# A change to a kernel

A Trainium2 kernel in raw Bass. Each change is traced through the code before it is run; then its result is given, and at the end why.

## The inputs

The reference program's inputs, by name, type and shape:

~~~text
x: float32 [4, 512, 128]
ctx_1024: float32 [4, 77, 128]
L0_xattn_Wq: float32 [128, 128]
L0_xattn_bq: float32 [128]
L0_xattn_Wk: float32 [128, 128]
L0_xattn_bk: float32 [128]
L0_xattn_Wv: float32 [128, 128]
L0_xattn_bv: float32 [128]
L0_xattn_Wo: float32 [128, 128]
L0_xattn_bo: float32 [128]
L0_ffn_w_router: float32 [8, 128]
L0_ffn_Wg: float32 [8, 256, 128]
L0_ffn_Wu: float32 [8, 256, 128]
L0_ffn_Wd: float32 [8, 128, 256]
L0_ffn_sg: float32 [256, 128]
L0_ffn_su: float32 [256, 128]
L0_ffn_sd: float32 [128, 256]
L1_attn_W_qkv: float32 [384, 128]
L1_xattn_ln_media_w: float32 [128]
L1_xattn_ln_media_b: float32 [128]
L1_xattn_ln_lat_w: float32 [128]
L1_xattn_ln_lat_b: float32 [128]
L1_xattn_Wq: float32 [128, 1024]
L1_xattn_bq: float32 [1024]
L1_xattn_Wkv: float32 [128, 2048]
L1_xattn_bkv: float32 [2048]
L1_xattn_Wout: float32 [1024, 128]
L1_xattn_bout: float32 [128]
L1_ffn_cn_w1: float32 [128, 128]
L1_ffn_cn_b1: float32 [128]
L1_ffn_cn_w2: float32 [128, 64]
L1_ffn_cn_b2: float32 [64]
L1_ffn_cn_w3: float32 [64, 32]
L1_ffn_cn_b3: float32 [32]
L1_ffn_cn_w4: float32 [32, 1]
L1_ffn_cn_b4: float32 [1]
L1_ffn_gc_w1: float32 [128, 64]
L1_ffn_gc_b1: float32 [64]
L1_ffn_gc_w2: float32 [64, 32]
L1_ffn_gc_b2: float32 [32]
L1_ffn_gc_w3: float32 [32, 1]
L1_ffn_gc_b3: float32 [1]
L1_ffn_adaptive_range: float32 [1]
~~~

## The kernel

This version passes the check below. Parts that the changes do not touch are left out, as marked.

~~~python
from contextlib import ExitStack
import concourse.bass as bass
from concourse import mybir
F32 = mybir.dt.float32
F32R = mybir.dt.float32r
U32 = mybir.dt.uint32
ACT = mybir.ActivationFunctionType
ALU = mybir.AluOpType
AX = mybir.AxisListType
P = 128
B, S, D = 4, 512, 128
NT = S // P
TILES = B * NT
CK = 77
NH = 16
DH = D // NH
DW = 64
INNER = NH * DW
NHP = NH // 2
PAIRS = B * NHP
KEYS = S + CK
KEYS_PAD = KEYS + 1
KB = (KEYS + P - 1) // P
E, HID = 8, 256
EXPERTS = E + 1
HB = HID // P
CYCLES = 3
LN_EPS = 1e-5
COS_EPS = 1e-8
L2_EPS = 1e-12
KSUM_EPS = 1e-6
LN_SCALE = 65536.0
SCALE_N = DH ** -0.5
SCALE_W = DW ** -0.5
D_NORMS = [("D", 0), ("D", 1), ("lat", 0), ("D", 2), ("lat", 1), ("D", 3), ("lat", 2), ("lat", 3)]
LN_KEYS = ([("A", b) for b in range(B)] + [("media", 0)] + [("B", b) for b in range(B)]
           + [("C", b) for b in range(B)] + D_NORMS
           + [("E", b) for b in range(B)] + [("F", b) for b in range(B)])
LN = {key: n for n, key in enumerate(LN_KEYS)}
# ... lines 40 to 57 left out
LAST_ROUTER = 3
BIAS_ROW = 5
D_INPUT, D_QKV, D_SUMS, D_NORMED = 1, 2, 3, 11
def early_batch(e_all, after):
    b, rest = divmod(e_all - after - EXPERTS + 1, EXPERTS)
    return b if rest == 0 and 0 <= b < B - 1 else None
# ... lines 64 to 104 left out
LA, LV = lane_a_tasks(), lane_v_tasks()
SLOTS = 2 * KB
STEPS = PAIRS
MAX_UNITS = {0: [0], 1: [1, 2], 2: [3, 4], 3: [5], 4: [6, 7], 5: [8, 9]}
# ... lines 109 to 123 left out
def splits(tasks, slot):
    now = [(key, 0) for key in tasks.get(slot, []) if key[0] in ("Q", "K", "Kt")]
    return ([(key, 1) for key in tasks.get(slot - 1, []) if key[0] in ("Q", "K")] + now
            + [(key, 1) for key, _ in now if key[0] == "Kt"])
PROLOGUE = ([("norm", 0), ("Q", 0), ("K", 0), ("Kt", 0), ("latT", 1), ("norm", 1), ("norm", 2), ("V", 0, 0), ("V", 0, 1),
# ... lines 129 to 131 left out
EPILOGUE = [("oT", PAIRS - 1), ("yE", B - 1)]
def proj_tasks():
    t = [key for key in PROLOGUE if key[0] not in ("max", "norm", "latT")]
    for p in range(STEPS):
        for slot in range(SLOTS):
            t += step_tasks(p).get(slot, [])
    return {key: n for n, key in enumerate(t + EPILOGUE)}
PJ = proj_tasks()
def decoder(nc, x, ctx, wq0, bq0, wk0, bk0, wv0, bv0, wo0, bo0, w_router, w_g, w_u, w_d, s_g, s_u, s_d, w_qkv,
# ... lines 141 to 143 left out
    with es:
        def sb(name, shape, dt=F32):
            return es.enter_context(nc.sbuf_tensor(name, shape, dt))
        def sem(name):
            return es.enter_context(nc.semaphore(name))
        X_EVEN = sb("X_EVEN", [P, TILES, D])
        x_odd_at = nc.sbuf_base
        X_ODD = sb("X_ODD", [P, TILES, D])
        XS = {"0": X_EVEN, "A": X_ODD, "B": X_EVEN, "C": X_ODD, "D": X_EVEN, "E": X_ODD}
        xt_at = nc.sbuf_base
        XT = sb("XT", [P, B, S])
        Y = sb("Y", [P, B, NT, D])
        big_at = nc.sbuf_base
        BIG = sb("BIG", [P, 6656])
        reg_at = nc.sbuf_base
        REG = sb("REG", [P, 6400])
# ... lines 160 to 162 left out
        MEDT = sb("MEDT", [P, B, KEYS_PAD - S])
# ... lines 164 to 171 left out
        hmask = sb("hmask", [P, NH])
# ... lines 173 to 177 left out
        b0s = sb("b0s", [P, 3])
# ... lines 179 to 186 left out
        bv0b = sb("bv0b", [P, P])
# ... lines 188 to 193 left out
        rn = sb("rn", [P, TILES])
# ... lines 195 to 214 left out
        QA = [[sb(f"QA{r}{h}", [P, S], F32R) for h in range(2)] for r in range(3)]
        KA = [[sb(f"KA{r}{h}", [P, KEYS_PAD], F32R) for h in range(2)] for r in range(3)]
        QB = [[sb(f"QB{r}{h}", [P, S], F32R) for h in range(2)] for r in range(3)]
# ... lines 218 to 224 left out
        VXA = sb("VXA", [P, 2, KB, NH, DW + 1])
        NW = HB * EXPERTS * D
        vflat = VXA[:].rearrange("p a j h d -> p (a j h d)")
        up_weights = vflat[:, 0:2 * NW].rearrange("p (a k d) -> p a k d", a=2, d=P)
        wgT, wuT, wdT = (vflat[:, NW * n:NW * n + NW].rearrange("p (k d) -> p k d", d=P) for n in range(3))
        def over(name, at, shape):
            return nc.alloc_sbuf_tensor_at(name, shape, F32R, offset=at)
        UPHI = over("UPHI", reg_at, [P, 2, EXPERTS * HB, P])
        UPLO = over("UPLO", vxa_at, [P, 2, EXPERTS * HB, P])
        XHI = over("XHI", reg_at + 4 * (6400 - 2 * S), [P, 2, S])
        XLO = over("XLO", xt_at, [P, B, S])
        WQHI, WQLO = over("WQHI", big_at + 4 * 5184, [P, INNER]), over("WQLO", wq1_at, [P, INNER])
        MEDHI, MEDLO = over("MEDHI", big_at + 4 * 6208, [P, B, KEYS_PAD - S]), over("MEDLO", medt_at, [P, B, KEYS_PAD - S])
        WKVHI, WKVLO = over("WKVHI", big_at + 4 * 3072, [P, 2 * INNER]), over("WKVLO", reg_at + 4 * (6400 - 2 * INNER), [P, 2 * INNER])
        LATHI, LATLO = over("LATHI", x_odd_at, [P, B, S]), over("LATLO", xt_at, [P, B, S])
        DG = Y[:].rearrange("p b t d -> p b (t d)")
        RBv = BIG[:, 0:2048].rearrange("p (b n) -> p b n", b=B)
        EX = BIG[:, 2048:6144].rearrange("p (r t n) -> p r t n", r=2, t=NT)
        GX = REG[:, 0:1024].rearrange("p (r n) -> p r n", r=2)
        SM = BIG[:, 0:2 * NH * CK].rearrange("p (r n) -> p r n", r=2)
        PT0 = BIG[0:CK, 2560:2560 + 2 * NH * P].rearrange("p (r h n) -> p r h n", r=2, h=NH)
        QT0 = vflat[:, 3 * NW:3 * NW + 2048].rearrange("p (b n) -> p b n", b=B)
        ctxT, k0T = (vflat[:, 3 * NW + n:3 * NW + n + B * CK].rearrange("p (b k) -> p b k", b=B) for n in (2048, 2048 + B * CK))
        ctxn = vflat[0:CK, 3 * NW + 2048 + 2 * B * CK:3 * NW + 2048 + 2 * B * CK + B * D].rearrange("p (b d) -> p b d", b=B)
        KBD = REG[:, 0:B * NH * CK].rearrange("p (b h k) -> p b h k", b=B, h=NH)
        bv1b = BIG[:, 5120:5120 + NHP * P].rearrange("p (c n) -> p c n", c=NHP)
        C0, C0T = Y, XT
        SG = BIG[:, 0:2048].rearrange("p (r n) -> p r n", r=4)
        HX = BIG[:, 2048:5120].rearrange("p (r k n) -> p r k n", r=3, k=HB)
        QD = X_EVEN[:].rearrange("p (b t) n -> p b t n", b=B)
        KD = Y
        VXv = vflat[:, 3 * NW:3 * NW + B * NT * (D + 1)].rearrange("p (b t n) -> p b t n", b=B, t=NT)
        SQ = vflat[:, 3 * NW + B * NT * (D + 1):3 * NW + B * NT * (D + 1) + 2 * NT * D].rearrange("p (a t n) -> p a t n", a=2, t=NT)
        NSQ = 2 * NT * NH
        sums_at = 3 * NW + B * NT * (D + 1) + 2 * NT * D
        SSQ = [vflat[:, sums_at + NSQ * b:sums_at + NSQ * b + NSQ] for b in range(B - 1)] + [BIG[:, 6520:6520 + NSQ]]
        KVB = BIG[:, 4096:4096 + B * (D + NH)].rearrange("p (b n) -> p b n", b=B)
        QTD = XT
        LAT, LATT = Y, XT
        PX = BIG[:, 0:2048].rearrange("p (r n) -> p r n", r=4)
        CT = BIG[:, 2048:2048 + 2 * NT * P].rearrange("p (r t n) -> p r t n", r=2, t=NT)
        OT = REG[:, 0:NHP * S].rearrange("p (c n) -> p c n", c=NHP)
        wkv1s = REG[:, 6400 - 2 * INNER:6400]
        FS = XT
        H1 = BIG[:, 0:2048].rearrange("p (b n) -> p b n", b=B)
        H2 = BIG[:, 2048:4096].rearrange("p (b n) -> p b n", b=B)
        H3 = BIG[:, 4096:6144].rearrange("p (b n) -> p b n", b=B)
        TH = REG[:, 0:2048].rearrange("p (b n) -> p b n", b=B)
        CP = REG[:, 2048:4096].rearrange("p (b n) -> p b n", b=B)
        PS = es.enter_context(nc.psum_tensor("PS", [P, 8, 512], F32))
        def bank_a(n):
            return PS[:, 4 + n % 2, :]
        def bank_v(n):
            return PS[:, 6 + n % 2, :]
        x_in = [sem(f"x_in{b}") for b in range(B)]
        ctx_in, w0_in, moe_in, qkv_in, perc_in, cn_in, wkv_in = (sem(n) for n in ("ctx_in", "w0_in", "moe_in", "qkv_in", "perc_in", "cn_in", "wkv_in"))
        consts = sem("consts")
        a_full, a_free, v_full, v_free = (sem(n) for n in ("a_full", "a_free", "v_full", "v_free"))
        var_ready, rstd_ready, x_ready = sem("var_ready"), sem("rstd_ready"), sem("x_ready")
        dve_seq, act_seq = sem("dve_seq"), sem("act_seq")
        sq_ready, ss_ready, rn_ready, diag_ready = (sem(n) for n in ("sq_ready", "ss_ready", "rn_ready", "diag_ready"))
        dots_ready, sim_ready, exp_ready = sem("dots_ready"), sem("sim_ready"), sem("exp_ready")
        xr_ready = sem("xr_ready")
        wide_hi, wide_lo, lathi_ready, latlo_ready, med_ready = (sem(n) for n in ("wide_hi", "wide_lo", "lathi_ready", "latlo_ready", "med_ready"))
        uphi_ready, uplo_ready, xhi_ready, xlo_ready = (sem(n) for n in ("uphi_ready", "uplo_ready", "xhi_ready", "xlo_ready"))
        kbd_ready, kbd_more, bv1_ready, bvb_ready = (sem(n) for n in ("kbd_ready", "kbd_more", "bv1_ready", "bvb_ready"))
        s0_ready, s0_sub, p0_ready, pv0_full, pv0_free = (sem(n) for n in ("s0_ready", "s0_sub", "p0_ready", "pv0_full", "pv0_free"))
        dl_ready, th_ready = sem("dl_ready"), sem("th_ready")
        g_ready, u_ready, silu_ready, h_ready = (sem(n) for n in ("g_ready", "u_ready", "silu_ready", "h_ready"))
        vx_ones, sqq_ready, ssq_ready, lnorm_ready, pow_ready, qkn_ready, spe_ready, sp_ready, kvb_ready = (
            sem(n) for n in ("vx_ones", "sqq_ready", "ssq_ready", "lnorm_ready", "pow_ready", "qkn_ready", "spe_ready", "sp_ready", "kvb_ready"))
        pj_full, pj_free, hi_ready, lo_ready = (sem(n) for n in ("pj_full", "pj_free", "hi_ready", "lo_ready"))
        mu_full, mu_free, cm_ready = (sem(n) for n in ("mu_full", "mu_free", "cm_ready"))
        c_in = [sem(f"c_in{r}") for r in range(3)]
        sw_ready, pw_ready, pv_ready, on_ready = (sem(n) for n in ("sw_ready", "pw_ready", "pv_ready", "on_ready"))
        gs_ready, coef_ready, state_ready, out_sem = (sem(n) for n in ("gs_ready", "coef_ready", "state_ready", "out_sem"))
        block = es.enter_context(nc.Block())
        N_W0, N_MOE, N_QKV, N_PERC, N_CN = 16 * 8, 16 * 6, 16 * 2, 16 * 10, 16 * 15
        WIDE = ([(wq1s[:, 512 * n:512 * n + 512], WQHI[:, 512 * n:512 * n + 512], WQLO[:, 512 * n:512 * n + 512]) for n in range(2)]
                + [(MEDT[:], MEDHI[:], MEDLO[:])]
                + [(wkv1s[:, 512 * n:512 * n + 512], WKVHI[:, 512 * n:512 * n + 512], WKVLO[:, 512 * n:512 * n + 512]) for n in range(4)])
        N_CONST = 19
        N_POOL = 22
        N_E_OPERANDS = 20
        def xtile(k, b):
            return XS[k][:, NT * b:NT * b + NT, :]
        @block.sync
        def _(sp):
# ... lines 313 to 315 left out
            for dst, src in ((wq0s, wq0), (wk0s, wk0), (wv0s, wv0), (wo0s, wo0)):
                sp.dma_start(dst[:], src).then_inc(w0_in, 16)
            for n, src in enumerate((bq0, bk0, bv0)):
                sp.dma_start(b0s[:, n:n + 1], src.rearrange("(p a) -> p a", a=1)).then_inc(w0_in, 16)
            sp.dma_start(bo0s[:], bo0.partition_broadcast(P)).then_inc(w0_in, 16)
            ne = HB * E * P
            for dst, src, shared in ((wgT, w_g, s_g), (wuT, w_u, s_u), (wdT, w_d, s_d)):
# ... lines 323 to 361 left out
        def _(pool):
# ... lines 363 to 367 left out
            for w in (cn2, cn3, cn4):
                pool.memset(w[:], 0.0).then_inc(consts, 1)
            pool.memset(hmask[:], 1.0).then_inc(consts, 1)
            pool.memset(twist[:], 0.0).then_inc(consts, 1)
            pool.memset(v0x[:], 1.0).then_inc(consts, 1)
# ... lines 373 to 385 left out
            setup = [0]
            def settled(ins):
                setup[0] += 1
                ins.then_inc(bvb_ready, 1)
                pool.wait_ge(bvb_ready, setup[0])
            def last_layers():
                pool.wait_ge(cn_in, N_CN)
                settled(pool.tensor_copy(cn4[0:32, :], w4col[:, 0:1].broadcast_to([32, P])))
                settled(pool.tensor_copy(gn3[:], w4col[:, 1:2].broadcast_to([32, P])))
            def rstd(key):
                n = LN[key]
                rows = CK if key[0] == "media" else P
                pool.wait_ge(var_ready, n + 1)
                pool.tensor_tensor(rs[0:rows, n, :], ve[0:rows, n, :], half_neg[0:rows, 0:NT], ALU.pow).then_inc(rstd_ready, 1)
            for b in range(B):
                pool.wait_ge(ss_ready, b + 1)
                pool.tensor_tensor(rn[:, NT * b:NT * b + NT], ss[:, NT * b:NT * b + NT], half_neg[:, 0:NT], ALU.pow).then_inc(rn_ready, 1)
            pool.wait_ge(w0_in, N_W0)
            settled(pool.tensor_copy(bv0b[:], b0s[:, 2:3].broadcast_to([P, P])))
            for r in range(3):
                for h in range(2):
                    lo = DW * (1 - h)
                    settled(pool.memset(QB[r][h][lo:lo + DW, :].bitcast(F32), 0.0))
                    settled(pool.memset(KBt[r][h][lo:lo + DW, :].bitcast(F32), 0.0))
            for r in range(3):
                for h in range(2):
                    lo = DW * (1 - h)
                    settled(pool.memset(KBt[r][h][lo:lo + 1, :].bitcast(F32), 1.0))
            for b in range(B):
                rstd(("A", b))
            rstd(("media", 0))
            pool.wait_ge(v_free, LV["k0",] + 1)
            for b in range(1, B):
                pool.tensor_tensor(KBD[:, b], k0T[:, b, :].unsqueeze(1).broadcast_to([P, NH, CK]),
                                   hmask[:].unsqueeze(2).broadcast_to([P, NH, CK]), ALU.mult).then_inc(kbd_more, 1)
            pool.wait_ge(v_free, LV["cb0",] + 1)
            def residual0(b):
                pool.wait_ge(a_full, LA["xT", "B", b] + 1)
                pool.tensor_tensor(xtile("A", b), xtile("A", b), CB0[:].unsqueeze(1).broadcast_to([P, NT, D]), ALU.add).then_inc(xr_ready, 1)
            for b in range(B - 1):
                residual0(b)
            def split_x(b):
                pool.wait_ge(xhi_ready, b + 1)
                pool.wait_ge(v_full, LV["router", b] + 1)
                pool.tensor_tensor(XLO[:, b, :], XT[:, b, :], XHI[:, b % 2, :].bitcast(F32), ALU.subtract).then_inc(xlo_ready, 1)
            def split_w(e):
                pool.wait_ge(uphi_ready, e + 1)
                blocks = slice(HB * e, HB * e + HB)
                pool.tensor_tensor(UPLO[:, :, blocks, :], up_weights[:, :, blocks, :], UPHI[:, :, blocks, :].bitcast(F32),
                                   ALU.subtract).then_inc(uplo_ready, 1)
            def split_wide(n):
                whole, lead, rest = WIDE[n]
                pool.wait_ge(wide_hi, n + 1)
                pool.tensor_tensor(rest, whole, lead.bitcast(F32), ALU.subtract).then_inc(wide_lo, 1)
            def split_lat(b):
                pool.wait_ge(lathi_ready, b + 1)
                pool.tensor_tensor(LATLO[:, b, :], LATT[:, b, :], LATHI[:, b, :].bitcast(F32), ALU.subtract).then_inc(latlo_ready, 1)
# ... lines 443 to 452 left out
            def invert(b):
                pool.wait_ge(ssq_ready, b + 1)
                pool.tensor_tensor(SSQ[b], SSQ[b], half_neg[:, 0:1].broadcast_to([P, NSQ]), ALU.pow).then_inc(pow_ready, 1)
            pool.memset(VXv[:, :, :, D:D + 1], 1.0).then_inc(vx_ones, 1)
            for b in range(B):
# ... lines 458 to 465 left out
            for key in D_NORMS:
# ... lines 467 to 471 left out
                if key == ("D", 3):
                    pool.wait_ge(v_full, LV["kv", B - 1] + 1)
                    settled(pool.memset(VXA[:, :, :, :, DW:DW + 1], 1.0))
                    split_wide(5)
# ... lines 476 to 478 left out
            for b in range(2, B):
                split_lat(b)
            pool.wait_ge(v_free, LV["cb1",] + 1)
            for b in range(B):
                pool.wait_ge(x_ready, LN["lat", b] + 1)
                pool.tensor_tensor(xtile("D", b), xtile("D", b), CB1[:].unsqueeze(1).broadcast_to([P, NT, D]), ALU.add).then_inc(xr_ready, 1)
            last_layers()
            for p in range(STEPS):
# ... lines 487 to 492 left out
        def _(act):
            def evac(key, dst, rows=P, cols=512, func=ACT.Copy, shape=None, **kw):
                n = LA[key]
                act.wait_ge(a_full, n + 1)
                src = bank_a(n)[0:rows, 0:cols]
                if shape:
                    src = src.rearrange(shape[0], **shape[1])
                act.activation(dst, src, func, **kw).then_inc(a_free, 1)
            act.wait_ge(consts, N_CONST)
            for b in range(B):
# ... lines 503 to 509 left out
            for b in range(B):
# ... lines 511 to 513 left out
                for j in range(NT):
                    act.wait_ge(sim_ready, NT * b + j + 1)
                    act.activation(EX[:, b % 2, j, :], EX[:, b % 2, j, :], ACT.Exp,
                                   accum_out=rsum[:, NT * b + j:NT * b + j + 1]).then_inc(exp_ready, 1)
            def input0(b):
                evac(("xT", "B", b), XT[:, b, :])
            def queries0(b):
                evac(("qT0", b), QT0[:, b, :], func=ACT.Identity, bias=b0s[:, 0:1])
            def exp0(tt):
                act.wait_ge(s0_sub, tt + 1)
                act.activation(SM[:, tt % 2, :], SM[:, tt % 2, :], ACT.Exp, scale=SCALE_N).then_inc(p0_ready, 1)
            def exp_top(b):
                act.wait_ge(dl_ready, b + 1)
                act.activation(th0[:, b, :], dl[:, b, :], ACT.Exp).then_inc(th_ready, 1)
            input0(0)
            def split_x(b):
                act.wait_ge(a_free, LA["xT", "C", b] + 1)
                if b >= 2:
                    act.wait_ge(u_ready, HB * EXPERTS * (b - 1))
                act.activation(XHI[:, b % 2, :], XT[:, b, :], ACT.Copy).then_inc(xhi_ready, 1)
            queries0(0)
            exp0(0)
            for tt in range(TILES):
# ... lines 537 to 542 left out
                for kind, b in between0(tt):
# ... lines 544 to 549 left out
                    elif kind == "media":
                        act.wait_ge(perc_in, N_PERC)
                        evac(("mediaT",), MEDT[:, :, 0:CK], cols=B * CK, shape=("p (b k) -> p b k", {"k": CK}),
                             func=ACT.Identity, scale=lnw[:, 0:1], bias=lnw[:, 1:2])
                        act.wait_ge(a_free, LA["mediaT",] + 1)
                        act.activation(MEDT[:, :, CK:CK + 1], MEDT[:, :, CK - 1:CK], ACT.Copy).then_inc(med_ready, 1)
                    elif kind == "xC":
# ... lines 557 to 569 left out
            def qkv(b):
                for t in range(NT):
                    n = LA["qkv", b, t]
                    act.wait_ge(a_full, n + 1)
                    act.activation(QD[:, b, t, :], bank_a(n)[:, 0:D], ACT.Copy)
                    act.activation(KD[:, b, t, :], bank_a(n)[:, D:2 * D], ACT.Copy)
                    act.activation(VXv[:, b, t, 0:D], bank_a(n)[:, 2 * D:3 * D], ACT.Copy).then_inc(a_free, 1)
                act.wait_ge(a_free, LA["qkv", b, NT - 1] + 1)
                if b:
                    act.wait_ge(ssq_ready, b)
                act.activation(SQ[:, 0], QD[:, b], ACT.Square).then_inc(sqq_ready, 1)
                act.activation(SQ[:, 1], KD[:, b], ACT.Square).then_inc(sqq_ready, 1)
            def split_wide(n):
                act.activation(WIDE[n][1], WIDE[n][0], ACT.Copy).then_inc(wide_hi, 1)
            for n in range(B * EXPERTS * HB):
# ... lines 585 to 598 left out
                if n == HB * EXPERTS + 2:
                    act.wait_ge(v_full, LV["cb1",] + 1)
                    act.wait_ge(med_ready, 1)
                    for m in range(3):
# ... lines 603 to 608 left out
            def soft_exp(b):
                act.wait_ge(qkn_ready, b + 1)
                act.activation(QD[:, b], QD[:, b], ACT.Exp).then_inc(spe_ready, 1)
                act.activation(KD[:, b], KD[:, b], ACT.Exp).then_inc(spe_ready, 1)
            def soft_ln(b):
                act.wait_ge(spe_ready, 2 * b + 2)
                act.activation(QD[:, b], QD[:, b], ACT.Ln, bias=ones[:, 0:1])
                act.activation(KD[:, b], KD[:, b], ACT.Ln, bias=ones[:, 0:1]).then_inc(sp_ready, 1)
            def latents(b):
                evac(("latT", b), LATT[:, b, :], func=ACT.Identity, scale=lnw[:, 2:3], bias=lnw[:, 3:4])
                act.wait_ge(a_free, LA["latT", b] + 1)
                act.activation(LATHI[:, b, :], LATT[:, b, :], ACT.Copy).then_inc(lathi_ready, 1)
            for b in range(B - 1):
# ... lines 622 to 637 left out
            evac(("qT", last), QTD[:, last, :])
            act.wait_ge(v_full, LV["oD", B - 1, 1] + 1)
            act.wait_ge(wkv_in, 16)
            for n in range(3, 7):
                split_wide(n)
            def hi(key, h):
# ... lines 644 to 656 left out
                for dst in dsts:
                    act.activation(dst, PS[own, 6 + n % 2, 0:width], ACT.Identity, bias=bias).then_inc(hi_ready, 1)
            for key in PROLOGUE:
                if key[0] in ("Q", "K", "Kt"):
# ... lines 661 to 664 left out
            for p in range(STEPS):
                tasks = step_tasks(p)
                for slot in range(SLOTS):
# ... lines 668 to 671 left out
                    if g >= 4:
                        act.wait_ge(pv_ready, g - 3)
                    act.activation(PX[0:rows, g % 4, :], PS[0:rows, g % 2, :], ACT.Exp, scale=SCALE_W).then_inc(pw_ready, 1)
                    for key, h in splits(tasks, slot):
                        hi(key, h)
# ... lines 677 to 694 left out
        def _(dve):
            count = [0]
            def link(ins):
                count[0] += 1
                ins.then_inc(dve_seq, 1)
                dve.wait_ge(dve_seq, count[0])
            def norm_stats(key, src, rows=P):
                n = LN[key]
                for t in range(NT):
                    ins = dve.bn_stats(out=st[0:rows, n % 2, t, :], in_=src[0:rows, t, :])
                link(ins)
                for t in range(NT):
                    ins = dve.bn_aggr(out=mv[0:rows, n, t, :], in_=st[0:rows, n % 2, t, :])
                link(ins)
                dve.tensor_scalar_add(ve[0:rows, n, :], mv[0:rows, n, :, 1], LN_EPS).then_inc(var_ready, 1)
            def norm_apply(key, src, dst, rows=P):
                n = LN[key]
                dve.wait_ge(rstd_ready, n + 1)
                for t in range(NT):
                    ins = dve.tensor_scalar(dst[0:rows, t, :], src[0:rows, t, :], mv[0:rows, n, t, 0:1], rs[0:rows, n, t:t + 1],
                                            ALU.subtract, ALU.mult)
                ins.then_inc(x_ready, 1)
            def norm(key, src, dst, rows=P):
                norm_stats(key, src, rows)
                norm_apply(key, src, dst, rows)
            dve.wait_ge(consts, N_CONST)
            dve.tensor_copy(iota[:], topi[:, 0, 0, :])
            link(dve.tensor_scalar_mul(hmask_s[:], hmask[:], SCALE_N))
            for b in range(B):
                dve.wait_ge(sq_ready, NT * (b + 1))
                cols = slice(NT * b, NT * b + NT)
                dve.tensor_scalar_max(ss[:, cols], ss[:, cols], 1e-37).then_inc(ss_ready, 1)
            for b in range(B):
                dve.wait_ge(rn_ready, b + 1)
                dve.tensor_tensor(DG[:, b, :].rearrange("p (t n) -> p t n", t=NT), ident[:].unsqueeze(1).broadcast_to([P, NT, P]),
                                  rn[:, NT * b:NT * b + NT].unsqueeze(2).broadcast_to([P, NT, P]), ALU.mult).then_inc(diag_ready, 1)
            def sims(b):
                for j in range(NT):
                    n = NT * b + j
                    dve.wait_ge(a_free, LA["rb", b] + 1)
                    link(dve.tensor_scalar(GX[:, n % 2, :], RBv[:, b, :], rn[:, n:n + 1], 1.0 / COS_EPS, ALU.mult, ALU.min))
                    dve.wait_ge(dots_ready, n + 1)
                    dve.wait_ge(sq_ready, TILES)
                    if b >= 2:
                        dve.wait_ge(v_full, LV["oA", b - 2] + 1)
                    dve.tensor_tensor(EX[:, b % 2, j, :], PS[:, j, :], GX[:, n % 2, :], ALU.mult).then_inc(sim_ready, 1)
            def out_a(b):
                n = LV["oA", b]
                cols = slice(NT * b, NT * b + NT)
                dve.wait_ge(exp_ready, NT * (b + 1))
                link(dve.reciprocal(rinv[:, cols], rsum[:, cols]))
                dve.wait_ge(v_full, n + 1)
                for t in range(NT):
                    ins = dve.scalar_tensor_tensor(Y[:, b, t, :], bank_v(n)[:, P * t:P * t + P], rinv[:, NT * b + t:NT * b + t + 1],
                                                   XS["0"][:, NT * b + t, :], ALU.mult, ALU.add)
                ins.then_inc(v_free, 1)
                dve.wait_ge(v_free, n + 1)
                link(dve.tensor_tensor(Y[:, b], Y[:, b], xtile("0", b), ALU.add))
                norm_stats(("A", b), Y[:, b])
            sims(0)
            def context0():
                n = LV["k0",]
                dve.wait_ge(v_full, n + 1)
                dve.wait_ge(w0_in, N_W0)
                dve.tensor_scalar_add(k0T[:].rearrange("p b k -> p (b k)"), bank_v(n)[:, 0:B * CK], b0s[:, 1:2]).then_inc(v_free, 1)
                dve.wait_ge(v_free, n + 1)
                dve.tensor_tensor(KBD[:, 0], k0T[:, 0, :].unsqueeze(1).broadcast_to([P, NH, CK]),
                                  hmask[:].unsqueeze(2).broadcast_to([P, NH, CK]), ALU.mult).then_inc(kbd_ready, 1)
                n = LV["v0",]
                dve.wait_ge(v_full, n + 1)
                dve.tensor_copy(v0x[:, :, :, 0:DH], bank_v(n)[0:CK, :].rearrange("p (b h d) -> p b h d", b=B, h=NH)).then_inc(v_free, 1)
                n = LV["cb0",]
                dve.wait_ge(v_full, n + 1)
                dve.tensor_tensor(CB0[:], bank_v(n)[:, 0:D], bo0s[:], ALU.add).then_inc(v_free, 1)
            for b in range(B):
                if b + 1 < B:
                    sims(b + 1)
                if b:
                    norm_apply(("A", b - 1), Y[:, b - 1], xtile("A", b - 1))
# ... lines 774 to 778 left out
            norm_apply(("A", B - 1), Y[:, B - 1], xtile("A", B - 1))
            norm_apply(("media", 0), ctx_sb, ctxn, rows=CK)
            def max_sub(tt):
# ... lines 782 to 787 left out
                if tt >= 2:
                    dve.wait_ge(v_full, LV["pT", tt - 2, 3] + 1)
                    dve.wait_ge(a_full, LA["pT", tt - 2, 2] + 1)
                sm = SM[:, r, :].rearrange("p (h k) -> p h k", k=CK)
                dve.tensor_tensor(sm[:, 0:12, :].rearrange("p (a h) k -> p a h k", a=2), wide,
# ... lines 793 to 795 left out
            def y_b(b):
                n = LV["yB", b]
                dve.wait_ge(v_full, n + 1)
                dve.wait_ge(xr_ready, b + 1)
                dve.tensor_tensor(Y[:, b], bank_v(n).rearrange("p (t d) -> p t d", t=NT), xtile("A", b), ALU.add).then_inc(v_free, 1)
                dve.wait_ge(v_free, n + 1)
                norm_stats(("B", b), Y[:, b])
            def divide0(tt):
                b, t = divmod(tt, NT)
                dve.wait_ge(pv0_full, tt + 1)
                o = PS[:, 3, 0:NH * (DH + 1)].rearrange("p (h d) -> p h d", h=NH)
                link(dve.reciprocal(r0[:, tt % 2, :], o[:, :, DH]))
                dve.tensor_tensor(C0[:, b, t, :].rearrange("p (h d) -> p h d", h=NH), o[:, :, 0:DH],
                                  r0[:, tt % 2, :].unsqueeze(2).broadcast_to([P, NH, DH]), ALU.mult).then_inc(pv0_free, 1)
            def route(b):
                n = LV["router", b]
                dve.wait_ge(v_full, n + 1)
                dve.tensor_copy(lg[:, b].rearrange("p t e -> p (t e)"), bank_v(n)[:, 0:NT * E]).then_inc(v_free, 1)
                dve.wait_ge(v_free, n + 1)
                for t in range(NT):
                    ins = dve.max(top[:, b, t, :], lg[:, b, t, :])
                link(ins)
                dve.tensor_tensor(dl[:, b, :], top[:, b, :, 1], top[:, b, :, 0], ALU.subtract).then_inc(dl_ready, 1)
                for t in range(NT):
                    ins = dve.max_index(topi[:, b, t, :], top[:, b, t, :], lg[:, b, t, :])
                link(ins)
                link(dve.tensor_copy(topf[:, b], topi[:, b, :, 0:2]))
# ... lines 823 to 836 left out
            for tt in range(TILES):
# ... lines 838 to 841 left out
                for g in (1, 3):
                    n = LV["pT", tt, g]
                    dve.wait_ge(v_full, n + 1)
                    dve.tensor_copy(PT0[:, tt % 2, 4 * g:4 * g + 4, :].rearrange("p h n -> p (h n)"), bank_v(n)[0:CK, :]).then_inc(v_free, 1)
                if tt:
                    divide0(tt - 1)
                if tt % NT == 3 and tt > NT:
                    norm_apply(("B", tt // NT - 1), Y[:, tt // NT - 1], xtile("B", tt // NT - 1))
# ... lines 850 to 858 left out
            def gate(n):
                e_all, k = divmod(n, HB)
                dve.wait_ge(silu_ready, n + 1)
                dve.wait_ge(u_ready, n + 1)
                if e_all >= 3:
                    dve.wait_ge(v_full, LV["down", (e_all - 3) // EXPERTS, (e_all - 3) % EXPERTS] + 1)
                dve.tensor_tensor(HX[:, e_all % 3, k, :], PS[:, 2 + n % 2, :], SG[:, n % 4, :], ALU.mult).then_inc(h_ready, 1)
            def sum_squares(b):
                dve.wait_ge(sqq_ready, 2 * b + 2)
                link(dve.tensor_reduce(SSQ[b], SQ.rearrange("p a t (h d) -> p (a t h) d", d=DH), AX.X, ALU.add))
                dve.tensor_scalar_max(SSQ[b], SSQ[b], L2_EPS ** 2).then_inc(ssq_ready, 1)
            def scale_qk(b):
                if b < B - 1:
                    dve.wait_ge(pow_ready, b + 1)
                else:
                    dve.wait_ge(lnorm_ready, 1)
                for a, x in enumerate((QD, KD)):
                    x = x[:, b].rearrange("p t (h d) -> p (t h) d", d=DH)
                    ins = dve.tensor_tensor(x, x, SSQ[b][:, NT * NH * a:NT * NH * (a + 1)].unsqueeze(2).broadcast_to([P, NT * NH, DH]), ALU.mult)
                ins.then_inc(qkn_ready, 1)
# ... lines 879 to 909 left out
                    norm_apply(("B", B - 1), Y[:, B - 1], xtile("B", B - 1))
# ... lines 911 to 920 left out
            def gather_kv(b):
                n = LV["kv", b]
                dve.wait_ge(v_full, n + 1)
                kv = bank_v(n)
                dve.tensor_tensor(KVB[:, b, 0:D].rearrange("p (h d) -> p h d", h=NH), kv[:, 0:D].rearrange("p (h d) -> p h d", h=NH),
                                  hmask_s[:].unsqueeze(2).broadcast_to([P, NH, DH]), ALU.mult)
                dve.tensor_scalar_add(kse[:, b:b + 1], kv[:, D:D + 1], KSUM_EPS).then_inc(v_free, 1)
                dve.wait_ge(v_free, n + 1)
                dve.tensor_scalar_mul(KVB[:, b, D:D + NH], hmask[:], kse[:, b:b + 1]).then_inc(kvb_ready, 1)
# ... lines 930 to 943 left out
            def apply_d(key):
                kind, b = key
                if kind == "D":
                    norm_apply(key, Y[:, b], xtile("D", b))
                else:
                    norm_apply(key, xtile("D", b), LAT[:, b])
# ... lines 950 to 1001 left out
            def value(key):
                _, b, u = key
                n = PJ[key]
                j, half = divmod(u, 2)
                rows = min(P, KEYS - P * j)
                if b == 0 and u == 0:
                    dve.wait_ge(bvb_ready, N_E_OPERANDS)
                dve.wait_ge(pj_full, n + 1)
                dve.tensor_copy(VXA[0:rows, b % 2, j, 8 * half:8 * half + 8, 0:DW],
                                PS[0:rows, 6 + n % 2, :].rearrange("p (h d) -> p h d", h=8)).then_inc(pj_free, 1)
            def c_rows(key):
                p = key[1]
                n = PJ[key]
                dve.wait_ge(pj_full, n + 1)
                if p >= 2:
                    dve.wait_ge(c_in[(p - 2) % 3], 32 * ((p - 2) // 3 + 1))
                dve.tensor_scalar_mul(crow[:, p % 2, :], PS[0:2 * NT, 6 + n % 2, 0:P], -1.0).then_inc(pj_free, 1)
# ... lines 1019 to 1033 left out
            def maxima(p, u):
                h, m = divmod(u, 5)
                g = 10 * p + u
                dve.wait_ge(mu_full, g + 1)
                if m < NT:
                    dve.tensor_reduce(mxm[:, p % 2, h, m:m + 1], PS[:, 2 + g % 2, :], AX.X, ALU.max).then_inc(mu_free, 1)
                else:
                    dve.tensor_reduce(mxt[:, p % 2, h, :], PS[:, 2 + g % 2, 0:NT * (KEYS_PAD - S)].rearrange("p (t k) -> p t k", t=NT),
                                      AX.X, ALU.max).then_inc(mu_free, 1)
                    dve.wait_ge(mu_free, g + 1)
                    dve.tensor_tensor(cmx[:, p % 2, h, :], mxm[:, p % 2, h, :], mxt[:, p % 2, h, :], ALU.max).then_inc(cm_ready, 1)
            def head_out(head):
                p, h = divmod(head, 2)
                b = p // NHP
                o = PS[:, 4 + head % 2, 0:NT * (DW + 1)].rearrange("p (t d) -> p t d", t=NT)
                dve.wait_ge(pv_ready, KB * (head + 1))
                link(dve.reciprocal(rden[:, head % 2, :], o[:, :, DW]))
                if p >= 2:
                    dve.wait_ge(pj_full, PJ["oT", p - 2] + 1)
                dve.tensor_tensor(CT[:, p % 2, :, DW * h:DW * h + DW], o[:, :, 0:DW],
                                  rden[:, head % 2, :].unsqueeze(2).broadcast_to([P, NT, DW]), ALU.mult).then_inc(on_ready, 1)
# ... lines 1055 to 1103 left out
            def back(b):
                n = LV["back", b]
                dve.wait_ge(v_full, n + 1)
                dve.tensor_tensor(Y[:, b], bank_v(n).rearrange("p (t d) -> p t d", t=NT), xtile("E", b), ALU.add).then_inc(v_free, 1)
                dve.wait_ge(v_free, n + 1)
                norm_stats(("F", b), Y[:, b])
                if b:
                    norm_apply(("F", b - 1), Y[:, b - 1], xtile("0", b - 1))
# ... lines 1112 to 1126 left out
        def _(pe):
            def lane_a(key, emit):
                n = LA[key]
                if n >= 2:
                    pe.wait_ge(a_free, n - 1)
                emit(bank_a(n)).then_inc(a_full, 1)
            def lane_v(key, emit):
                n = LV[key]
                if n >= 2:
                    pe.wait_ge(v_free, n - 1)
                emit(bank_v(n)).then_inc(v_full, 1)
            def mm(dst, lhsT, rhs, start=True, stop=True, **kw):
                return pe.matmul(dst, lhsT, rhs, start=start, stop=stop, **kw)
            def product(dst, a_hi, a_lo, b_hi, b_lo):
                mm(dst, a_hi, b_hi, stop=False)
                mm(dst, a_hi, b_lo, start=False, stop=False)
                return mm(dst, a_lo, b_hi, start=False)
            def transposes(srcs, rows=P):
                def emit(bank):
                    for n, src in enumerate(srcs):
                        ins = pe.transpose(bank[0:src.shape[1], rows * n:rows * n + rows], src, ident[0:rows, 0:rows])
                    return ins
                return emit
            def tiles_of(x3):
                return [x3[:, t, :] for t in range(NT)]
# ... lines 1152 to 1155 left out
            def dots(b):
                pe.wait_ge(diag_ready, b + 1)
                lane_a(("rb", b), lambda bank: mm(bank, ones[:], DG[:, b, :]))
                pe.wait_ge(a_free, LA["xT", "A", b] + 1)
                for j in range(NT):
                    if b:
                        pe.wait_ge(sim_ready, NT * (b - 1) + j + 1)
                    mm(PS[:, j, :], XT[:, b, P * j:P * j + P], XT[:, b, :]).then_inc(dots_ready, 1)
            def out_a(b):
                pe.wait_ge(exp_ready, NT * (b + 1))
                def emit(bank):
                    for i in range(NT):
                        for j in range(NT):
                            ins = mm(bank[:, P * i:P * i + P], EX[:, b % 2, j, P * i:P * i + P], XS["0"][:, NT * b + j, :],
                                     start=j == 0, stop=j == NT - 1)
                    return ins
                lane_v(("oA", b), emit)
            def context0():
                pe.wait_ge(ctx_in, 16)
                lane_a(("ctxT",), transposes([ctx_sb[:, b, :] for b in range(B)], rows=CK))
                pe.wait_ge(a_free, LA["ctxT",] + 1)
                pe.wait_ge(w0_in, N_W0)
                lane_v(("k0",), lambda bank: mm(bank[:, 0:B * CK], wk0s[:], ctxT[:].rearrange("p b k -> p (b k)")))
                def v0(bank):
                    for b in range(B):
                        ins = mm(bank[0:CK, D * b:D * b + D], ctxT[:, b, :], wv0s[:])
                    return ins
# ... lines 1183 to 1192 left out
            def input0(b):
                pe.wait_ge(x_ready, LN["A", b] + 1)
                lane_a(("xT", "B", b), transposes(tiles_of(xtile("A", b))))
            def queries0(b):
                pe.wait_ge(a_free, LA["xT", "B", b] + 1)
                lane_a(("qT0", b), lambda bank: mm(bank, wq0s[:], XT[:, b, :]))
            def input_c(b):
                pe.wait_ge(x_ready, LN["B", b] + 1)
                lane_a(("xT", "C", b), transposes(tiles_of(xtile("B", b))))
            def route(b):
                pe.wait_ge(a_free, LA["xT", "C", b] + 1)
                pe.wait_ge(qkv_in, N_QKV)
                def router(bank):
                    for t in range(NT):
                        ins = mm(bank[:, E * t:E * t + E], XT[:, b, P * t:P * t + P], wrT[:])
                    return ins
                lane_v(("router", b), router)
            def scores0(tt):
                b, t = divmod(tt, NT)
                pe.wait_ge(a_free, LA["qT0", b] + 1)
                if b == 0:
                    pe.wait_ge(kbd_ready, 1)
                else:
                    pe.wait_ge(kbd_more, b)
                if tt:
                    pe.wait_ge(s0_sub, tt)
                for n, (h0, hn) in enumerate(((0, 6), (6, 6), (12, 4))):
                    ins = mm(PS[:, n, 0:hn * CK], QT0[:, b, P * t:P * t + P], KBD[:, b, h0:h0 + hn, :].rearrange("p h k -> p (h k)"))
                ins.then_inc(s0_ready, 1)
            def turn0(tt):
                pe.wait_ge(p0_ready, tt + 1)
                sm = SM[:, tt % 2, :].rearrange("p (h k) -> p h k", k=CK)
                for g in range(4):
                    lane = lane_a if g % 2 == 0 else lane_v
                    lane(("pT", tt, g), transposes([sm[:, 4 * g + i, :] for i in range(4)]))
            def weigh0(tt):
                b = tt // NT
                pe.wait_ge(a_free, LA["pT", tt, 2] + 1)
                pe.wait_ge(v_free, LV["pT", tt, 3] + 1)
                if tt:
                    pe.wait_ge(pv0_free, tt)
                for h in range(NH):
                    ins = mm(PS[:, 3, (DH + 1) * h:(DH + 1) * (h + 1)], PT0[:, tt % 2, h, :], v0x[:, b, h, :])
                ins.then_inc(pv0_full, 1)
            def c_t(b):
                pe.wait_ge(pv0_free, NT * b + NT)
                lane_a(("cT", b), transposes([C0[:, b, t, :] for t in range(NT)]))
            def y_b(b):
                pe.wait_ge(a_free, LA["cT", b] + 1)
                def emit(bank):
                    for t in range(NT):
                        ins = mm(bank[:, P * t:P * t + P], C0T[:, b, P * t:P * t + P], wo0s[:])
                    return ins
                lane_v(("yB", b), emit)
# ... lines 1247 to 1249 left out
            for tt in range(TILES):
# ... lines 1251 to 1255 left out
                for kind, b in between0(tt):
                    if kind == "cT":
                        c_t(b)
                    elif kind == "x":
                        input0(b)
                    elif kind == "q":
                        queries0(b)
                    elif kind == "y":
                        y_b(b)
                    elif kind == "media":
                        pe.wait_ge(x_ready, LN["media", 0] + 1)
                        lane_a(("mediaT",), transposes([ctxn[:, b, :] for b in range(B)], rows=CK))
                    elif kind == "xC":
                        input_c(b)
                    elif kind == "route":
                        route(b)
            input_c(B - 2)
            weigh0(TILES - 1)
            c_t(B - 1)
            pe.wait_ge(moe_in, N_MOE)
            def up(e_all):
                b, e = divmod(e_all, EXPERTS)
                if b == 0:
                    pe.wait_ge(uplo_ready, e + 1)
                if e == 0:
                    pe.wait_ge(xlo_ready, b + 1)
                parts = XHI[:, b % 2, :], XLO[:, b, :]
                for k in range(HB):
                    n = HB * e_all + k
                    if n >= 2:
                        pe.wait_ge(silu_ready, n - 1)
                    product(PS[:, n % 2, :], UPHI[:, 0, HB * e + k, :], UPLO[:, 0, HB * e + k, :], *parts).then_inc(g_ready, 1)
                    if n >= 2:
                        pe.wait_ge(h_ready, n - 1)
                    product(PS[:, 2 + n % 2, :], UPHI[:, 1, HB * e + k, :], UPLO[:, 1, HB * e + k, :], *parts).then_inc(u_ready, 1)
            def down(e_all):
                b, e = divmod(e_all, EXPERTS)
                pe.wait_ge(h_ready, HB * (e_all + 1))
                def emit(bank):
                    for t in range(NT):
                        for k in range(HB):
                            ins = mm(bank[:, P * t:P * t + P], HX[:, e_all % 3, k, P * t:P * t + P], wdT[:, HB * e + k, :],
                                     start=k == 0, stop=k == HB - 1)
                    return ins
                lane_v(("down", b, e), emit)
            def bias_row():
                pe.wait_ge(bv1_ready, 1)
                pe.wait_ge(perc_in, N_PERC)
                def emit(bank):
                    for c in range(NHP):
                        ins = mm(bank[:, 0:D], bv1b[:, c, :], wout1s[:, c, :], start=c == 0, stop=c == NHP - 1)
                    return ins
                lane_v(("cb1",), emit)
            def input_d(b):
                pe.wait_ge(x_ready, LN["C", b] + 1)
                lane_a(("xT", "D", b), transposes(tiles_of(xtile("C", b))))
            def qkv(b):
                pe.wait_ge(a_free, LA["xT", "D", b] + 1)
                pe.wait_ge(vx_ones, 1)
                for t in range(NT):
                    lane_a(("qkv", b, t), lambda bank: mm(bank[:, 0:3 * D], XT[:, b, P * t:P * t + P], wqkvT[:].rearrange("p k n -> p (k n)")))
            pe.wait_ge(s0_sub, TILES)
            up(0)
            y_b(B - 1)
# ... lines 1320 to 1333 left out
            def keys_values(b):
                pe.wait_ge(sp_ready, b + 1)
                lane_a(("qT", b), transposes([QD[:, b, t, :] for t in range(NT)]))
                def kv(bank):
                    for t in range(NT):
                        ins = mm(bank[:, 0:D + 1], KD[:, b, t, :], VXv[:, b, t, :], start=t == 0, stop=t == NT - 1)
                    return ins
                lane_v(("kv", b), kv)
            def latents(b):
                pe.wait_ge(x_ready, LN["lat", b] + 1)
                lane_a(("latT", b), transposes(tiles_of(LAT[:, b])))
            def output_d(b):
                pe.wait_ge(a_free, LA["qT", b] + 1)
                pe.wait_ge(kvb_ready, b + 1)
                for h in range(2):
                    def emit(bank):
                        for t in range(2):
                            tt = 2 * h + t
                            ins = mm(bank[:, (D + NH) * t:(D + NH) * (t + 1)], QTD[:, b, P * tt:P * tt + P], KVB[:, b, :])
                        return ins
                    lane_v(("oD", b, h), emit)
# ... lines 1355 to 1364 left out
            output_d(3)
            pe.wait_ge(v_free, LV["oD", B - 1, 1] + 1)
            pe.wait_ge(silu_ready, B * EXPERTS * HB)
            pe.wait_ge(wide_lo, 5)
            def s_wide(p, slot):
# ... lines 1370 to 1372 left out
                if g == 0:
                    pe.wait_ge(bvb_ready, N_E_OPERANDS)
                    pe.wait_ge(a_free, LA["latT", B - 1] + 1)
                if slot == 0:
                    pe.wait_ge(c_in[r], 32 * (p // 3 + 1))
# ... lines 1378 to 1397 left out
            def max_unit(p, u):
# ... lines 1399 to 1405 left out
                if m < NT:
                    mm(PS[:, 2 + g % 2, :], QA[r][h][:, P * m:P * m + P], KA[r][h][:, 0:S]).then_inc(mu_full, 1)
                else:
                    w = KEYS_PAD - S
# ... lines 1410 to 1483 left out
            def back(b):
                pe.wait_ge(state_ready, B * (CYCLES - 1) + b + 1)
                lane_v(("back", b), transposes([FS[:, b, P * t:P * t + P] for t in range(NT)]))
# ... lines 1487 to 1507 left out
_INS = ["x", "ctx_1024", "L0_xattn_Wq", "L0_xattn_bq", "L0_xattn_Wk", "L0_xattn_bk", "L0_xattn_Wv", "L0_xattn_bv",
# ... lines 1509 to 1514 left out
def kernel(**inputs):
# ... lines 1516 to 1520 left out
    def blocks(w):
        return w.reshape(-1, P, w.shape[-1]).transpose(1, 0, 2)
# ... lines 1523 to 1531 left out
    for name in _INS:
# ... lines 1533 to 1535 left out
        args.append(nc.dram_tensor(f"in_{name}", a.shape, mybir.dt.from_np(a.dtype), kind="ExternalInput").ap())
    args.append(nc.dram_tensor("out", (B, S, D), F32, kind="ExternalOutput").ap())
# ... lines 1538 to 1541 left out
~~~

## The check

Each version is built for the chip and then run in the instruction-level simulator with its race detector on. The run must end, and the outputs must be finite and agree with the reference within bounds. A version can fail by a data race, a semaphore race, a deadlock, NaN or inf, wrong values, a read of memory that it has not written, or a refusal by the build. The simulator fills memory that was never written with NaN and refuses most reads of bytes that still belong to an earlier tile.

## Change 1, to the kernel above

~~~diff
--- before.py
+++ after.py
@@ -240,7 +240,7 @@
         DG = Y[:].rearrange("p b t d -> p b (t d)")
         RBv = BIG[:, 0:2048].rearrange("p (b n) -> p b n", b=B)
         EX = BIG[:, 2048:6144].rearrange("p (r t n) -> p r t n", r=2, t=NT)
-        GX = REG[:, 0:1024].rearrange("p (r n) -> p r n", r=2)
+        GX = REG[:, 0:1536].rearrange("p (r n) -> p r n", r=3)
         SM = BIG[:, 0:2 * NH * CK].rearrange("p (r n) -> p r n", r=2)
         PT0 = BIG[0:CK, 2560:2560 + 2 * NH * P].rearrange("p (r h n) -> p r h n", r=2, h=NH)
         QT0 = vflat[:, 3 * NW:3 * NW + 2048].rearrange("p (b n) -> p b n", b=B)
@@ -283,6 +283,7 @@
         var_ready, rstd_ready, x_ready = sem("var_ready"), sem("rstd_ready"), sem("x_ready")
         dve_seq, act_seq = sem("dve_seq"), sem("act_seq")
         sq_ready, ss_ready, rn_ready, diag_ready = (sem(n) for n in ("sq_ready", "ss_ready", "rn_ready", "diag_ready"))
+        gx_ready = sem("gx_ready")
         dots_ready, sim_ready, exp_ready = sem("dots_ready"), sem("sim_ready"), sem("exp_ready")
         xr_ready = sem("xr_ready")
         wide_hi, wide_lo, lathi_ready, latlo_ready, med_ready = (sem(n) for n in ("wide_hi", "wide_lo", "lathi_ready", "latlo_ready", "med_ready"))
@@ -400,8 +401,26 @@
             for b in range(B):
                 pool.wait_ge(ss_ready, b + 1)
                 pool.tensor_tensor(rn[:, NT * b:NT * b + NT], ss[:, NT * b:NT * b + NT], half_neg[:, 0:NT], ALU.pow).then_inc(rn_ready, 1)
-            pool.wait_ge(w0_in, N_W0)
-            settled(pool.tensor_copy(bv0b[:], b0s[:, 2:3].broadcast_to([P, P])))
+            for b in range(B):
+                for j in range(NT):
+                    n = NT * b + j
+                    if j == 0:
+                        pool.wait_ge(a_free, LA["rb", b] + 1)
+                    if n >= 3:
+                        pool.wait_ge(sim_ready, n - 2)
+                    pool.tensor_scalar(GX[:, n % 3, :], RBv[:, b, :], rn[:, n:n + 1], 1.0 / COS_EPS, ALU.mult, ALU.min).then_inc(gx_ready, 1)
+                if b < 2:
+                    rstd(("A", b))
+                if b == 0:
+                    pool.wait_ge(w0_in, N_W0)
+                    settled(pool.tensor_copy(bv0b[:], b0s[:, 2:3].broadcast_to([P, P])))
+            for b in range(2, B):
+                rstd(("A", b))
+            rstd(("media", 0))
+            pool.wait_ge(v_free, LV["k0",] + 1)
+            for b in range(1, B):
+                pool.tensor_tensor(KBD[:, b], k0T[:, b, :].unsqueeze(1).broadcast_to([P, NH, CK]),
+                                   hmask[:].unsqueeze(2).broadcast_to([P, NH, CK]), ALU.mult).then_inc(kbd_more, 1)
             for r in range(3):
                 for h in range(2):
                     lo = DW * (1 - h)
@@ -411,13 +430,6 @@
                 for h in range(2):
                     lo = DW * (1 - h)
                     settled(pool.memset(KBt[r][h][lo:lo + 1, :].bitcast(F32), 1.0))
-            for b in range(B):
-                rstd(("A", b))
-            rstd(("media", 0))
-            pool.wait_ge(v_free, LV["k0",] + 1)
-            for b in range(1, B):
-                pool.tensor_tensor(KBD[:, b], k0T[:, b, :].unsqueeze(1).broadcast_to([P, NH, CK]),
-                                   hmask[:].unsqueeze(2).broadcast_to([P, NH, CK]), ALU.mult).then_inc(kbd_more, 1)
             pool.wait_ge(v_free, LV["cb0",] + 1)
             def residual0(b):
                 pool.wait_ge(a_full, LA["xT", "B", b] + 1)
@@ -731,13 +743,12 @@
             def sims(b):
                 for j in range(NT):
                     n = NT * b + j
-                    dve.wait_ge(a_free, LA["rb", b] + 1)
-                    link(dve.tensor_scalar(GX[:, n % 2, :], RBv[:, b, :], rn[:, n:n + 1], 1.0 / COS_EPS, ALU.mult, ALU.min))
+                    dve.wait_ge(gx_ready, n + 1)
                     dve.wait_ge(dots_ready, n + 1)
                     dve.wait_ge(sq_ready, TILES)
                     if b >= 2:
                         dve.wait_ge(v_full, LV["oA", b - 2] + 1)
-                    dve.tensor_tensor(EX[:, b % 2, j, :], PS[:, j, :], GX[:, n % 2, :], ALU.mult).then_inc(sim_ready, 1)
+                    dve.tensor_tensor(EX[:, b % 2, j, :], PS[:, j, :], GX[:, n % 3, :], ALU.mult).then_inc(sim_ready, 1)
             def out_a(b):
                 n = LV["oA", b]
                 cols = slice(NT * b, NT * b + NT)
@@ -1269,8 +1280,8 @@
                         input_c(b)
                     elif kind == "route":
                         route(b)
+            weigh0(TILES - 1)
             input_c(B - 2)
-            weigh0(TILES - 1)
             c_t(B - 1)
             pe.wait_ge(moe_in, N_MOE)
             def up(e_all):
~~~

### Trace

1. The hunks in order.
 - `GX` grows from `REG[:, 0:1024]` (2 slots of 512) to `REG[:, 0:1536]` (3 slots).
 - A new semaphore `gx_ready` is added.
 - Pool: the `bv0b` copy, the four `rstd(("A", b))`, `rstd(("media", 0))` and the `KBD[:, 1:]` products move earlier, and Pool now also computes `GX` (16 `tensor_scalar` operations). The old places are removed.
 - DVE `sims`: the wait on `a_free` and the linked `GX` write go; a wait on `gx_ready` and index `n % 3` come.
 - PE: `weigh0(TILES - 1)` moves ahead of `input_c(B - 2)`.

2. Is the new Pool operand set legal? `GX` is SBUF, `RBv` is `BIG` (SBUF), and `rn[:, n:n + 1]` is a [P, 1] SBUF scalar. No PSUM is touched, so the Trainium skill's rule that GpSimd cannot access PSUM is kept. The semaphore count rises by one; the names printed come to well under 256. Nothing here is refused.

3. Is `rn` complete when Pool reads it as a scalar? Pool wrote `rn` for batch b itself, and consecutive Pool instructions do not fence one another. The wait is `pool.wait_ge(a_free, LA["rb", b] + 1)`. The `rb` task is emitted by PE after `pe.wait_ge(diag_ready, b + 1)`, and DVE makes diag after `dve.wait_ge(rn_ready, b + 1)`. That chain runs from the `rn` completion to the read, and the same `a_free` wait covers `RBv[:, b, :]`, evacuated by ACT.

4. `GX` slot reuse: write n goes to slot n % 3, last read by sim n - 3. n = 0, 1, 2: no wait. n = 3: `sim_ready` >= 1, so sim 0 has finished with slot 0. n = 8: >= 6, sim 5 done. n = 15: >= 13, sim 12 done. Each wait is exactly the one needed. On the DVE side, `gx_ready` >= n + 1 comes from one engine's increments, in order of n. The ring closes.

5. Does slot 2 (columns 1024 to 1535) collide with `KBD`? Each `KBD[:, b]` is 16 * 77 = 1232 columns, so `KBD[:, 0]` covers 0 to 1231 and `KBD[:, 1]` covers 1232 to 2463. Pool writes `KBD[:, 1]` over part of slot 2, last read by sim 14. Before that write Pool has passed `rstd(("A", 3))`, which waits on `var_ready` from `out_a(3)`. `out_a(3)` first waits `exp_ready` 16, and ACT's exps wait `sim_ready` up to 16. So all reads of `GX` are over by then, if Pool gets that far.

6. Does Pool get that far? Its stream after the `rn` operations, in queue order, is:
 - b = 0: wait `a_free` for rb 0; `GX` n = 0, 1, 2; wait `sim_ready` >= 1; `GX` n = 3. `gx_ready` reaches 4.
 - `if b < 2: rstd(("A", b))`: `n = LN[key]` is 0, so `pool.wait_ge(var_ready, 1)`.
 - the `w0_in` wait and the `bv0b` copy.
 - b = 1: `GX` n = 4 to 7, bringing `gx_ready` to 5 to 8.

 So `gx_ready` 5 lies behind `var_ready` 1.

7. Who makes `var_ready` 1? The printed increment is in `norm_stats`: `dve.tensor_scalar_add(ve...).then_inc(var_ready, 1)`. The first printed caller is `out_a(b)`, on its last line. The DVE stream from its first wait to the batch loop is printed without a gap: the constants, `ss`, the diagonals, the definitions of `sims` and `out_a`, `sims(0)`, the definition of `context0`, then
 `for b in range(B): if b + 1 < B: sims(b + 1)` and `if b: norm_apply(...)`, and only then the left-out lines 774 to 778.
 No `out_a` or `norm_stats` call stands ahead of `sims(1)`.

8. DVE by hand. `sims(0)`: n = 0 to 3 wait `gx_ready` 1 to 4; all arrive, and `sim_ready` goes to 4. Loop b = 0: `sims(1)`, j = 0, n = 4: `dve.wait_ge(gx_ready, 5)`. `gx_ready` is 4. DVE stops here, with `out_a(0)` still ahead of it in program order.

 Pool meanwhile stands at `var_ready` >= 1, value 0. Its queue is in order, so `GX` n = 4 cannot pass the wait. DVE's queue is in order too, so `norm_stats(("A", 0), ...)` cannot pass the `gx_ready` wait.

9. Could anything else break the cycle? `gx_ready` is incremented only on the new Pool line. `var_ready` could be raised before `sims(1)` only by code outside the printed DVE stretch. Left-out parts exist in other engines, but every printed use makes it DVE's signal for a variance, and `ve` for A 0 needs `Y[:, 0]`, which `out_a(0)` writes. The old code had no such cycle: DVE computed `GX` itself, and Pool's `rstd(("A", 0))` could wait as long as it liked, since DVE needed `rstd_ready` only at `norm_apply(("A", 0), ...)` in iteration b = 1, after `out_a(0)`.

10. Does the rest of the machine matter? PE's `dots(1)` needs `sim_ready` >= 1 to 4 and may finish; ACT runs the four exps of batch 0; PE's `out_a(0)` may even fill its bank. All of that leaves `var_ready` at 0, because DVE is the one that must evacuate the bank.

11. The PE swap. `weigh0(15)` uses neither lane helper, so lane numbering is untouched. It waits `a_free` for pT 15, 2, `v_free` for pT 15, 3 and `pv0_free` 15. DVE serves the `v_free` copies and `divide0(14)` in the tt = 15 trip, before `norm_apply(("B", 2), ...)`, the source of the x_ready that `input_c(2)` wants. The swap asks for earlier things first, so it adds no cycle in the printed lines; `between0` is left out and is not needed here.

12. Weighing. The slot ring, the overlap with `KBD` and the `rn` read are all ordered. The fault is the placement of `rstd(("A", 0))` between the `GX` batches 0 and 1 while DVE runs `sims(1)` ahead of `out_a(0)`: Pool waits for `var_ready` 1, DVE for `gx_ready` 5, on every schedule. It comes early, and no race was found before it. The forecast is that the run stops in a deadlock.

Verdict before the run: it deadlocks (chance of passing: 3 in 100).

### Result

The version deadlocked.

~~~text
DeadlockException: Deadlock detected!
simulate(): machine quiescent with 54 timeline(s) still parked — deadlock:
  core 0 I-112: parked on SemWait { wait: SyncWait { sync_type: semaphore, id: 151, ant_name: Some("u_ready"), wait_mode: sem_ge_imm, wait_value: Some(72), wait_reg: None }, receive_overhead_ns: 0 }
  core 0 I-266: parked on SemWait { wait: SyncWait { sync_type: semaphore, id: 116, ant_name: Some("var_ready"), wait_mode: sem_ge_imm, wait_value: Some(1), wait_reg: None }, receive_overhead_ns: 35 }
  core 0 I-2810: parked on SemWait { wait: SyncWait { sync_type: semaphore, id: 125, ant_name: Some("gx_ready"), wait_mode: sem_ge_imm, wait_value: Some(5), wait_reg: None }, receive_overhead_ns: 11 }
  core 0 I-522: parked on SemWait { wait: SyncWait { sync_type: semaphore, id: 127, ant_name: Some("sim_ready"), wait_mode: sem_ge_imm, wait_value: Some(5), wait_reg: None }, receive_overhead_ns: 8 }
[cut]
~~~

## Trying a fix

Steps 6 to 8 found this: Pool's `rstd(("A", 0))` is parked on `var_ready` 1, DVE's `sims(1)` on `gx_ready` 5. The `sim_ready` 5 wait follows from it. Each interleaved `rstd` must move behind the next `GX` batch, for b = 0 and b = 1 alike.

~~~diff
--- before.py
+++ after.py
@@ -410,6 +410,6 @@
                         pool.wait_ge(sim_ready, n - 2)
                     pool.tensor_scalar(GX[:, n % 3, :], RBv[:, b, :], rn[:, n:n + 1], 1.0 / COS_EPS, ALU.mult, ALU.min).then_inc(gx_ready, 1)
-                if b < 2:
-                    rstd(("A", b))
+                if 0 < b < 3:
+                    rstd(("A", b - 1))
                 if b == 0:
                     pool.wait_ge(w0_in, N_W0)
~~~

Pool now supplies `gx_ready` 8 before it asks for `var_ready` 1, and 12 before 2, matching `sims(b + 1)` ahead of the likely place of `out_a(b)` in the left-out lines. The `rstd` order stays A 0 to A 3, each once, and the slot waits are unchanged. The remaining risk is a hidden fault in left-out lines, such as another user of `REG` columns 1024 to 1535; that seems small. Chance of passing: 87 in 100.

The patched version failed with a data race.

~~~text
RaceCondition: Serialization hazard (Pool instruction with Q7 core 4 writing SBUF partitions 64-79 then Pool instruction with Q7 core 0 writing SBUF partitions 64-79): the earlier instruction is Pool instruction #53 and engine Pool is only synchronized with Pool instructions through #48 when the current instruction issues; two Q7 cores both reading, or both writing, the same 16 SBUF partitions at the same time can corrupt data and hang the Pool engine (seen on trn2 hardware). Make the Pool engine wait for the earlier instruction's completion before it issues the current one.
Earlier instruction:
I-308 :  PL TensorTensor out=[dt.float32@REG_set+3696:[[6400, 128], [1, 1232]]] in=[dt.float32@VXA_set+9499:[[10400, 128], [0, 16], [1, 77]], dt.float32@hmask_set:[[16, 128], [1, 16], [0, 77]]] op=AluOpType.mult  update:S[kbd_more]++1
Current instruction:
[cut]
~~~

### A second try, on top of the first

The first fault is gone: the run passes the `GX` batches and shows a race that the deadlock hid. Pool instruction #53 is I-308, the `KBD` product at column 3696 = 3 * 1232, so b = 3; it spans 128 partitions, and core 4 writes 64 to 79. The current instruction is cut, but next comes the `QB` memset with h = 0, lo = 64; cores count from its start partition, so core 0 writes 64 to 79. Pool is synchronized only through #48. The change set this off by moving the `KBD` loop directly ahead of the memsets, which used to follow the settled `bv0b` copy. Pool must wait for its own `kbd_more` 3 there. Among printed lines the later `QB` and `KBt` memsets are each settled, and no other place has this slip.

~~~diff
--- before.py
+++ after.py
@@ -422,4 +422,5 @@
                 pool.tensor_tensor(KBD[:, b], k0T[:, b, :].unsqueeze(1).broadcast_to([P, NH, CK]),
                                    hmask[:].unsqueeze(2).broadcast_to([P, NH, CK]), ALU.mult).then_inc(kbd_more, 1)
+            pool.wait_ge(kbd_more, B - 1)
             for r in range(3):
                 for h in range(2):
~~~

The loop raises `kbd_more` exactly B - 1 = 3 times, all on Pool and ahead of the wait, so the wait can be met and covers #53 before the first memset issues. Every `QB` and `KBt` memset is settled after that, and the following Pool instructions start from finished ones. No count that another engine waits for changes. What remains is a fault in left-out lines or one later in the run that this race hid. Chance of passing: 87 in 100.

The patched version passed the check.

The run confirms that the cycle is gone and that the wait ends the reported race; the patched version was not run on a chip. The patch cures both faults. It gives up the earlier places of `rstd` for A 0 and A 1, and any overlap of the last `KBD` product with the first memset. The first try put the remaining risk in left-out lines; the fault that its run met stands in printed lines, although the message's second instruction is cut. Placing that product's wait inside the loop, or restoring the memsets' old place, should also end the race; neither was run. The PE swap was not tested alone.

## Why change 1 failed

For the deadlock the rule is that an in-order queue cannot serve a signal from behind a wait that needs it. It comes from the code; the Trainium skill's PSUM page says the VectorE and GpSimdE queues are strict FIFO, so a chip should hang likewise (not run). The older kernel had no cycle because DVE wrote `GX` itself.

The race has its own rule. A Pool compute instruction's Q7 cores are counted from its operand's start partition, so an operand that starts at 0 and spans 128 partitions and one that starts at 64 put different cores on the same 16 partitions. The Trainium skill's GPSIMD page adds that consecutive Pool instructions are not a barrier between cores, so a completion wait or an explicit drain has to stand between the two, even though they write different columns. Before the change the memsets stood ahead of the `KBD` products, and `settled` waited for each memset before the next instruction.

The trace in hindsight. The forecast was right, and by the true cause; steps 6 and 8 decided it.

Step 1 is wrong on one point: the `bv0b` copy moves later in Pool's order, behind `GX` trips 0 to 3 and `rstd(("A", 0))`, not earlier. In step 7 the first printed caller of `norm_stats` is strictly the helper `norm`, which no printed line ahead of `sims(1)` calls. Neither slip touches the verdict. That no `out_a` call stands ahead of `sims(1)` is printed, as step 7 says; the call of `out_a(0)` itself is not.

Step 12 says that no race was found before the deadlock, and none lay before it. The trace did miss one behind it: step 1 notes that the `KBD` products move earlier, but no step asks which Pool instruction they now precede. The first try's run showed it. The patched version passed with the `KBD` overlap of step 5 and the PE swap of step 11 in place, which agrees with both steps; neither was tested alone.

To carry over. When work that feeds one engine moves to another engine's in-order stream, write out both streams and check that no wait ahead of a moved item needs something that the consumer produces only after its own wait for that item.
